# A change to a kernel

A Trainium2 kernel in raw Bass. Each change is traced through the code before it is run; then its result is given, and at the end why.

## The inputs

From the reference program:

~~~python
kernel_name = 'mk_lm_tower_d1_tok_ids1024_r4_69df43'
~~~

The reference program's inputs, by name, type and shape:

~~~text
x: int32 [32, 512]
L0_tok_W: float32 [256, 50257]
L0_attn_Win_f: float32 [1024, 256]
L0_attn_convw_f: float32 [512, 4]
L0_attn_convb_f: float32 [512]
L0_attn_Wx_f: float32 [80, 512]
L0_attn_Wdt_f: float32 [512, 16]
L0_attn_bdt_f: float32 [512]
L0_attn_Alog_f: float32 [512, 32]
L0_attn_Dp_f: float32 [512]
L0_attn_Wout_f: float32 [256, 512]
L0_attn_ln_g_f: float32 [256]
L0_attn_ln_b_f: float32 [256]
L0_attn_Win_b: float32 [1024, 256]
L0_attn_convw_b: float32 [512, 4]
L0_attn_convb_b: float32 [512]
L0_attn_Wx_b: float32 [80, 512]
L0_attn_Wdt_b: float32 [512, 16]
L0_attn_bdt_b: float32 [512]
L0_attn_Alog_b: float32 [512, 32]
L0_attn_Dp_b: float32 [512]
L0_attn_Wout_b: float32 [256, 512]
L0_attn_ln_g_b: float32 [256]
L0_attn_ln_b_b: float32 [256]
L0_attn_Wfuse: float32 [256, 512]
L0_attn_bfuse: float32 [256]
L0_ffn_ln1_weight: float32 [256]
L0_ffn_ln1_bias: float32 [256]
L0_ffn_ln2_weight: float32 [256]
L0_ffn_ln2_bias: float32 [256]
L0_ffn_qkv_weight: float32 [384, 256]
L0_ffn_proj_weight: float32 [256, 256]
L0_ffn_router_weight: float32 [256, 8]
L0_ffn_moe_w1: float32 [8, 256, 512]
L0_ffn_moe_w2: float32 [8, 512, 256]
~~~

## The kernel

This version passes the check below. Parts that the changes do not touch are left out, as marked.

~~~python
import numpy as np
from contextlib import ExitStack
import concourse.bass as bass
from concourse import mybir
F32 = mybir.dt.float32
F32R = mybir.dt.float32r
BF16 = mybir.dt.bfloat16
I32 = mybir.dt.int32
U32 = mybir.dt.uint32
ALU = mybir.AluOpType
ACT = mybir.ActivationFunctionType
AX_X = mybir.AxisListType.X
P = 128
# ... lines 14 to 19 left out
RK = 16
NX = 2 * NS + RK
DT_ROWS = (2 * NS, 3 * NS)
NXR = DT_ROWS[1] + RK
TAPS = 4
SEQ = 512
# ... lines 26 to 34 left out
def mamba_stage(nc, tok_ids, table, w, h1_dram):
    ctx = ExitStack()
    with ctx:
        def sb(name, shape, dt=F32):
            return ctx.enter_context(nc.sbuf_tensor(name, shape, dt))
        def sem(name):
            return ctx.enter_context(nc.semaphore(name))
# ... lines 42 to 60 left out
        ident = sb("ident", [P, P])
# ... lines 62 to 105 left out
        names = """c_tab cv xl_ok ld_win0 ld_win1 ld_w0 ld_w1 ld_ids prep_a win_ok split
# ... lines 107 to 109 left out
          fl_ok s_ps o_ps fo_ok sq_ok ss_ps rv_ok rr_ok f_ps fin_ok h1_st acc gt2 e_bc e_da e_tp e_h e_hc e_y""".split()
        S = {n: sem("m_" + n) for n in names}
# ... lines 112 to 122 left out
        def weights(eng, d):
# ... lines 124 to 133 left out
            for dst, name in ((convb, "convb"), (bdt, "bdt"), (dp, "Dp"), (lng, "ln_g")):
                eng.dma_start(dst[d][:], k[name]).then_inc(done, 16)
# ... lines 136 to 141 left out
        def _(sp):
# ... lines 143 to 151 left out
            def store_residual(s):
                sp.wait_ge(S["h0_ok"], s + 1)
                dst = h1_dram[bass.ds(s * SEQ, SEQ), :].rearrange("(j p) c -> p j c", p=P)
                sp.dma_start(dst, h0c[:, bass.ds(s % 2, 1)].squeeze(1)).then_inc(S["h1_st"], 16)
# ... lines 156 to 192 left out
        def _(pool):
# ... lines 194 to 199 left out
            pool.memset(ident[:], 0.0).then_inc(S["c_tab"], 1)
            pool.wait_ge(S["c_tab"], 4)
            pool.affine_select(out=ident[:], in_=ident[:], compare_op=ALU.not_equal, fill=1.0, base=0,
                               pattern=[[-1, P]], channel_multiplier=1).then_inc(S["c_tab"], 1)
            pool.wait_ge(S["c_tab"], 5)
            pool.affine_select(out=smask0[:], in_=ones[0:NS, :], compare_op=ALU.is_gt, fill=0.0, base=0,
# ... lines 206 to 234 left out
            def keep_residual(s):
# ... lines 236 to 239 left out
                pool.tensor_tensor(h0c[:, bass.ds(s % 2, 1)].squeeze(1), g[:],
                                   cvec[:].unsqueeze(1).to_broadcast([P, TT, DM]), ALU.add).then_inc(S["h0_ok"], 1)
            def add_rows(t, d, s):
# ... lines 243 to 247 left out
                dst = h1_dram[bass.ds(s * SEQ, SEQ), :].rearrange("(j p) c -> p j c", p=P)
                pool.dma_start(dst, fb[d][:], accum_op=ALU.add).then_inc(S["acc"], 16)
# ... lines 250 to 286 left out
        def _(act):
            weights(act, 1)
            def scan_weights():
# ... lines 290 to 295 left out
                for d in range(DIRS):
                    act.activation(amat[d][:], amat[d][:], ACT.Copy, scale=-1.0).then_inc(S["prep_a"], 1)
                act.wait_ge(S["prep_a"], 3 * DIRS)
            def row_var(t):
# ... lines 300 to 302 left out
                act.activation(r2[:], pss[:, 0:TT], ACT.Identity, bias=eps[:], scale=1.0 / DM).then_inc(S["rv_ok"], 1)
            def ln_apply(s):
# ... lines 305 to 307 left out
                for j in range(TT):
                    act.activation(xn[:, j, :], g[:, j, :], ACT.Identity, bias=shift[:, j:j + 1],
                                   scale=rstd[:, j:j + 1]).then_inc(S["xn_ok"], 1)
            def xt_copy(s):
                for k in range(KD):
                    act.wait_ge(S["xt_ps"], KD * s + k + 1)
                    act.activation(xt[0][:, k, :], pj[k][:], ACT.Copy).then_inc(S["xt_ok"], 1)
            def last_tap_and_bias(t, d, tiles):
                tap = TAPS - 1
                for m in tiles:
# ... lines 318 to 321 left out
                    act.activation(uc[d][:, m, :], pj[m][:], ACT.Identity, bias=convb[d][:, m:m + 1],
                                   scale=convw[d][:, m, tap:tap + 1]).then_inc(S["a_ok"], 1)
# ... lines 324 to 333 left out
            def xd_copy(t, d):
# ... lines 335 to 337 left out
                act.activation(xd[d][0:NXR, :], px[0:NXR, :], ACT.Copy).then_inc(S["xd_ok"], 1)
# ... lines 339 to 351 left out
            def softplus_exp(t, halves=range(NP)):
                for h in halves:
                    mm = slice(2 * h, 2 * h + 2)
# ... lines 355 to 357 left out
                    act.activation(y[:, mm, :], lg[:, mm, :], ACT.Exp, scale=-1.0).then_inc(S["y_ok"], 1)
            def softplus_sum(t, halves=range(NP)):
                for h in halves:
                    mm = slice(2 * h, 2 * h + 2)
# ... lines 362 to 364 left out
                    act.activation(wk[:, mm, :], y[:, mm, :], ACT.Identity, bias=1.0).then_inc(S["w_ok"], 1)
            def softplus_log(t, halves=range(NP)):
                for h in halves:
                    mm = slice(2 * h, 2 * h + 2)
                    act.wait_ge(S["w_ok"], NP * t + h + 1)
                    act.activation(lg[:, mm, :], wk[:, mm, :], ACT.Ln).then_inc(S["l_ok"], 1)
            def decays(t, d):
                for m in range(MD):
                    act.wait_ge(S["dt_ok"], t + 1)
                    act.activation(y[:, m, :], v[:, m, :], ACT.Exp, scale=amat[d][:, m, 0:1]).then_inc(S["da_ok"], 1)
            def project_copies(t):
                for k in range(KD):
# ... lines 377 to 380 left out
                    act.activation(fo[:, k, :], po[k][:], ACT.Copy).then_inc(S["fo_ok"], 1)
            def finish(t, d):
# ... lines 383 to 385 left out
                for j in range(TT):
                    act.wait_ge(S["f_ps"], 2 * t + j // 2 + 1)
                    act.activation(fb[d][:, j, :], po[j // 2][:, (j % 2) * DM:(j % 2 + 1) * DM], ACT.Copy,
                                   scale=r3[:, j:j + 1]).then_inc(S["fin_ok"], 1)
            def more_states(t, d):
                wait_apart(act, S["fl_ok"], 3 * t + 3)
                go = act.value_load(live[0:1, d:d + 1], min_val=0, max_val=1)
                with act.If(go > 0):
                    with act.Fori(1, NS) as n:
                        c = act.snap(act_count)
                        for m in range(MD):
                            act.wait_ge(S["e_h"], c * MD + m + 1)
                            act.wait_ge(S["h_ok"], MD * t + m + 1)
                            act.activation(y[:, m, :], v[:, m, :], ACT.Exp, scale=amat[d][:, m, bass.ds(n, 1)]
# ... lines 400 to 461 left out
        def _(pe):
            mm = nc.tensor.matmul
            pe.wait_ge(S["c_tab"], 5)
            def fused_bias():
                weights_in(pe)
                pe.wait_ge(S["rows_ok"], 1)
                for d in range(DIRS):
                    for k in range(KD):
                        mm(po[0][:, 0:DM], fo[:, 0, (d * KD + k) * P:(d * KD + k + 1) * P], wfus[d][:, k, :],
                           start=(d == 0 and k == 0), stop=False)
                mm(po[0][:, 0:DM], ones[0:1, :], bfus[:], start=False, stop=True).then_inc(S["ct_ok"], 1)
            def turn_x(s):
                pe.wait_ge(S["xn_ok"], TT * (s + 1))
                for k in range(KD):
                    if not (isinstance(s, int) and s == 0):
                        pe.wait_ge(S["vc_ok"], MD * (2 * s - 1) + k + 1)
                    for j in range(TT):
                        i = nc.tensor.transpose(pj[k][:, j * P:(j + 1) * P], xn[:, j, k * P:(k + 1) * P], ident[:])
                    i.then_inc(S["xt_ps"], 1)
            def in_proj(t, d, half, tiles):
                ps = ("u_ps", "z_ps")[half]
                for m in tiles:
# ... lines 484 to 489 left out
                    for k in range(KD):
                        for n, (wp, xp) in enumerate(PARTS):
                            i = mm(pj[m][:], win[d][wp][:, k, c:c + P], xt[xp][:, k, :],
                                   start=(k == 0 and n == 0), stop=(k == KD - 1 and n == 2))
                    i.then_inc(S[ps], 1)
            def x_dbl(t, d):
                if not (isinstance(t, int) and t == 0):
                    pe.wait_ge(S["fl_ok"], 3 * t)
                for m in range(MD):
                    pe.wait_ge(S["uc_ok"], MD * t + m + 1)
                    i = mm(px[0:NXR, :], wx[d][:, m, :], uc[d][:, m, :], start=(m == 0), stop=(m == MD - 1))
                i.then_inc(S["xd_ps"], 1)
            def dt_proj(t, d):
                pe.wait_ge(S["xd_ok"], t + 1)
                for m in range(MD):
                    pe.wait_ge(S["z_ok"], MD * t + m + 1)
                    rows = slice(DT_ROWS[m % 2], DT_ROWS[m % 2] + RK)
                    mm(pj[m][:], wdt[d][rows, m * P:(m + 1) * P], xd[d][rows, :], start=True, stop=True
                       ).then_inc(S["dt_ps"], 1)
            def dead_sums(t, d):
                pe.wait_ge(S["xm_ok"], t + 1)
                for m in range(MD):
                    i = mm(px[:, m:m + 1], wdta[d][2 * NS:NX, m * P:(m + 1) * P], xmax[2 * NS:NX, :],
                           start=True, stop=True)
                i.then_inc(S["qd_ps"], 1)
            def dead_count(t):
                pe.wait_ge(S["gt_ok"], 2 * t + 2)
                mm(px[:, 8:8 + MD], ones[:], dgt[:], start=True, stop=True).then_inc(S["cnt_ps"], 1)
            def state_sum(t):
# ... lines 519 to 523 left out
                mm(pss[:], smask0[:], bcp[:], start=True, stop=True).then_inc(S["s_ps"], 1)
            def out_proj(t, d):
                for k in range(KD):
                    if k == 0 and not (isinstance(t, int) and t == 0):
                        pe.wait_ge(S["fin_ok"], TT * t)
                    for m in range(MD):
                        pe.wait_ge(S["yz_ok"], NP * t + m // 2 + 1)
                        i = mm(po[k][:], wout[d][:, m, k * P:(k + 1) * P], yz[:, m, :],
                               start=(m == 0), stop=(m == MD - 1))
                    i.then_inc(S["o_ps"], 1)
            def row_squares(t, last=False):
# ... lines 535 to 537 left out
                for j in range(TT):
                    for k in range(KD):
                        i = mm(pss[:, j:j + 1], sq[:, k, j * P:(j + 1) * P], ones[:, 0:1],
                               start=(k == 0), stop=(k == KD - 1))
                i.then_inc(S["ss_ps"], 1)
            def fusion(t, d):
                pe.wait_ge(S["fo_ok"], KD * (t + 1))
                for h in range(2):
                    for jj in range(2):
                        j = 2 * h + jj
                        for k in range(KD):
                            i = mm(po[h][:, jj * DM:(jj + 1) * DM], fo[:, k, j * P:(j + 1) * P], wfus[d][:, k, :],
# ... lines 550 to 588 left out
        def _(dve):
# ... lines 590 to 639 left out
            def conv(t, d):
                for pair, n in ((0, 0), (0, 1), (0, 2), (1, 0), (1, 1), (1, 2)):
                    tap = TAPS - 2 - n
                    late, early = slice(n + 1, SEQ), slice(0, SEQ - n - 1)
                    to, of = (late, early) if d == 0 else (early, late)
                    for m in (2 * pair, 2 * pair + 1):
                        if n == 0:
                            dve.wait_ge(S["a_ok"], MD * t + m + 1)
                        else:
                            dve.wait_ge(S["cv"], PAD * MD * t + 6 * pair + 2 * (n - 1) + m % 2 + 1)
                        stt(uc[d][:, m, to], pj[m][:, of], convw[d][:, m, tap:tap + 1], uc[d][:, m, to],
                            ALU.mult, ALU.add).then_inc(S["cv"], 1)
            def bc_product(t, d):
                dve.wait_ge(S["xd_ok"], t + 1)
                if not (isinstance(t, int) and t == 0):
                    dve.wait_ge(S["s_ps"], t)
# ... lines 656 to 672 left out
            def pairs():
                return [(h, slice(2 * h, 2 * h + 2)) for h in range(NP)]
            def over_pair(row):
                return row.unsqueeze(1).to_broadcast([P, 2, SEQ])
            def softplus(t):
                for h, mm in pairs():
                    dve.wait_ge(S["w_ok"], NP * t + h + 1)
                    dve.wait_ge(S["l_ok"], NP * t + h + 1)
                    stt(wk[:, mm, :], wk[:, mm, :], 1.0, lg[:, mm, :], ALU.subtract, ALU.subtract
                        ).then_inc(S["g_ok"], 1)
                    dve.wait_ge(S["g_ok"], NP * t + h + 1)
                    tt(wk[:, mm, :], y[:, mm, :], wk[:, mm, :], ALU.subtract).then_inc(S["d0_ok"], 1)
# ... lines 685 to 687 left out
            def scan(t, d):
                step = slice(None) if d == 0 else slice(None, None, -1)
# ... lines 690 to 694 left out
            def dead_part(t, d):
                dve.wait_ge(S["s_ps"], t + 1)
                dve.wait_ge(S["fl_ok"], 3 * t + 2)
                for h, mm in pairs():
                    stt(qq[:, mm, :], over_pair(pss[:]), dall[:], v[:, mm, :], ALU.mult, ALU.mult
# ... lines 700 to 704 left out
            def outputs(t, d):
                dve.wait_ge(S["h_ok"], MD * (t + 1))
                tt(tp[:], tp[:], bb[d][:, 1, :].unsqueeze(1).to_broadcast([P, MD, SEQ]), ALU.mult
                   ).then_inc(S["hc_ok"], 1)
            def more_states(t, d):
                wait_apart(dve, S["fl_ok"], 3 * t + 3)
                go = dve.value_load(live[0:1, d:d + 1], min_val=0, max_val=1)
                step = slice(None) if d == 0 else slice(None, None, -1)
# ... lines 713 to 735 left out
            def sums(t):
                for h, mm in pairs():
                    dve.wait_ge(S["hc_ok"], t + 1)
                    dve.wait_ge(S["q2_ok"], MD * t + 2 * h + 2)
                    tt(tp[:, mm, :], tp[:, mm, :], qq[:, mm, :], ALU.add).then_inc(S["yv_ok"], 1)
            def gate(t, d):
# ... lines 742 to 744 left out
                for h, mm in pairs():
                    dve.wait_ge(S["yv_ok"], NP * t + h + 1)
                    tt(yz[:, mm, :], tp[:, mm, :], zs[d][:, mm, :], ALU.mult).then_inc(S["yz_ok"], 1)
# ... lines 748 to 753 left out
            bias_rows()
            xt_low(0)
            conv(0, 0)
            split_win(1)
            bc_product(0, 0)
            out_weights()
            dead_test(0, 0)
            dead_mask(0, 0)
            softplus(0)
            softplus_end(0)
            def slots(s):
                for d in range(DIRS):
                    t = 2 * s + d
                    conv(t + 1, 1 - d)
                    if d == 0:
                        ln_stats(s + 1)
                    dead_part(t, d)
                    scan(t, d)
                    bc_product(t + 1, 1 - d)
                    outputs(t, d)
                    more_states(t, d)
                    if d == 0:
                        xt_low(s + 1)
                    sums(t)
                    gate(t, d)
                    dead_test(t + 1, 1 - d)
                    softplus(t + 1)
                    dead_mask(t + 1, 1 - d)
                    softplus_end(t + 1)
            slots(0)
            with dve.Fori(1, NSEQ) as s:
                slots(s)
NCH = 32
BB = 16
NG = 4
NQ = 4
# ... lines 790 to 796 stand in the diff
V_BANK = (2, 3)
GD = NG * HD
TOP = 2
PAIR = 512
RING = 4
X_ROWS = NSEQ * SEQ + PAIR
XW = DM + 4
TOKEN, FIRST, AHEAD, SECOND = DM, DM + 1, DM + 2, DM + 3
PICKS = 14
ROUTES = 27
TABLES = 11 + NQ + 2 + 2 * NE + NQ
NT = NSEQ * SEQ // P
MASKED = -2.0 ** 127
def attention_stage(nc, w, h1_dram, out, xd_dram, both_all):
    ctx = ExitStack()
    with ctx:
        def sb(name, shape, dt=F32):
            return ctx.enter_context(nc.sbuf_tensor(name, shape, dt))
        wq = sb("a_wq", [P, KD, QT, P])
        wp = sb("a_wp", [P, 2, DM])
        wr = sb("a_wr", [P, KD, NE])
# ... lines 818 to 824 stand in the diff
        h1 = [sb(f"a_h1{i}", [P, TT, DM]) for i in range(RING)]
        stats = sb("a_stats", [P, TT, 6])
        mv = sb("a_mv", [P, TT, 2])
        ve = sb("a_ve", [P, 2, TT])
        rs1 = sb("a_rs1", [P, 2, TT])
        mean = sb("a_mean", [P, NCH * TT])
# ... lines 831 to 838 stand in the diff
        mx = sb("a_mx", [P, BB, NG])
        sm = sb("a_sm", [P, BB, NG])
        rs = sb("a_rs", [P, BB, NG])
        pt = sb("a_pt", [P, BB, P])
        ao = sb("a_ao", [P, 2, SEQ])
        fi = sb("a_fi", [P, TT, DM])
        hh = sb("a_hh", [P, TT, DM])
        bs = sb("a_bs", [P, TT, DM])
        st2 = sb("a_st2", [P, TT, 6])
        mv2 = sb("a_mv2", [P, TT, 2])
        ve2 = sb("a_ve2", [P, TT])
        rr2 = sb("a_rr2", [P, TT])
        x2t = sb("a_x2t", [P, KD, SEQ])
        lgc = sb("a_lgc", [P, TT, NE])
        expert = sb("a_expert", [P, NE])
        seen = sb("a_seen", [P, NE])
        ones = sb("a_ones", [P, P], BF16)
        before = sb("a_before", [P, P], BF16)
        top = sb("a_top", [P, TOP, TT])
        pick = [sb(f"a_pick{k}", [P, TT]) for k in range(TOP)]
        gap = sb("a_gap", [P, TT])
        odds = sb("a_odds", [P, TT])
        whole = sb("a_whole", [P, TT])
        first = sb("a_first", [P, TT])
        token = sb("a_token", [P, TT])
        flag = sb("a_flag", [P, TT, NE])
        rest = sb("a_rest", [P, TT, NE])
        hot = [sb(f"a_hot{k}", [P, TT, NE]) for k in range(TOP)]
        both = sb("a_both", [P, TT, NE], BF16)
        row = sb("a_row", [P, TT, NE])
        hrow = [sb(f"a_hrow{k}", [P, TT, NE]) for k in range(TOP)]
        dest = sb("a_dest", [P, TOP, TT])
        idx = sb("a_idx", [P, TOP, TT], I32)
        xs = [sb(f"a_xs{i}", [P, TT, XW]) for i in range(2)]
        A = [ctx.enter_context(nc.psum_tensor(f"a_pa{i}", [P, SEQ], F32)) for i in range(4)]
        B = [ctx.enter_context(nc.psum_tensor(f"a_pb{i}", [P, SEQ], F32)) for i in range(4)]
        names = """c0 ld_w ld_h0 ld_h1 ld_h2 ld_h3 st1 rq1 core_ok t1_ps lt_ok qk_ps qk_ok v_ps v_ok s_ps mx_ok
          sub_ok ex_ok su_ok rc_ok p_ok pt_ps pt_ok av_ps ao_ok pr_ps fi_ok hh_ok bs_ok st2 ve2 rr2 x2_ok t2_ps x2t_ok
          lg_ps lg_ok st_b rt rk_ps od_ok scat""".split()
        S = {n: ctx.enter_context(nc.semaphore("a_" + n)) for n in names}
        block = ctx.enter_context(nc.Block())
        def wait_apart(eng, *waits):
            waits = [(s, v if isinstance(v, int) else eng.to_reg(v)) for s, v in waits]
            eng.wait_ge(S["c0"], 1)
# ... lines 883 to 891 left out
        def _(sp):
            for dst, name in ((wq, "wq"), (wr, "wr")):
                src = w[name].rearrange("(k p) j e -> p k j e", p=P) if name == "wq" else \
                    w[name].rearrange("(k p) e -> p k e", p=P)
                sp.dma_start(dst[:], src).then_inc(S["ld_w"], 16)
# ... lines 897 to 899 left out
            def load(c):
                for j in range(TT):
                    sp.dma_start(h1[c % RING][:, j, :], h1_v[bass.ds(c * BB + 4 * j, 4), :, :]
                                 ).then_inc(S[f"ld_h{c % RING}"], 16)
            def results(c):
                for j in range(TT):
                    sp.dma_start(out_v[bass.ds(c * BB + 4 * j, 4), :, :], bs[:, j, :]).then_inc(S["st_b"], 16)
            def slot(c):
                if c > 0:
                    sp.wait_ge(S["bs_ok"], c)
                if c > 2:
                    sp.wait_ge(S["scat"], 16 * TT * TOP * (c - 2))
                if c + RING - 1 < NCH:
                    load(c + RING - 1)
                if c > 0:
                    results(c - 1)
            for c in range(RING - 1):
                load(c)
            for c in range(NCH + 1):
                slot(c)
            sp.wait_ge(S["st_b"], 16 * TT * NCH)
            for i in range(RING):
                sp.wait_ge(S[f"ld_h{i}"], 16 * TT * (NCH // RING))
        @block.gpsimd
        def _(pool):
            pool.memset(nh[:], -0.5).then_inc(S["c0"], 1)
            pool.wait_ge(S["c0"], 1)
            done = 1
            for tile, value in ((ident, 0.0), (cmask, 0.0), (vmask, 0.0), (gmask, 1.0)):
                pool.memset(tile[:], value).then_inc(S["c0"], 1)
                done += 1
                pool.wait_ge(S["c0"], done)
            pool.affine_select(out=gmask[:], in_=gmask[:], compare_op=ALU.is_ge, fill=0.0, base=0,
                               pattern=[[-HD, NG]], channel_multiplier=1).then_inc(S["c0"], 1)
            pool.wait_ge(S["c0"], done + 1)
            pool.affine_select(out=gmask[:], in_=gmask[:], compare_op=ALU.is_ge, fill=0.0, base=HD - 1,
                               pattern=[[HD, NG]], channel_multiplier=-1).then_inc(S["c0"], 1)
            pool.wait_ge(S["c0"], done + 2)
            done += 2
            pool.affine_select(out=ident[:], in_=ident[:], compare_op=ALU.not_equal, fill=1.0, base=0,
# ... lines 940 to 952 stand in the diff
                pool.memset(vmask[S_A * q:S_A * (q + 1), HD * q:HD * (q + 1)], 1.0).then_inc(S["c0"], 1)
                done += 1
                pool.wait_ge(S["c0"], done)
            pool.memset(ones[:], 1.0).then_inc(S["c0"], 1)
            pool.wait_ge(S["c0"], done + 1)
            pool.affine_select(out=before[:], in_=ones[:], compare_op=ALU.is_gt, fill=0.0, base=0,
                               pattern=[[1, P]], channel_multiplier=-1).then_inc(S["c0"], 1)
            pool.wait_ge(S["c0"], done + 2)
            done += 2
            for e in range(NE):
                pool.memset(expert[:, e:e + 1], float(e)).then_inc(S["c0"], 1)
                pool.wait_ge(S["c0"], done + 1)
                pool.memset(seen[:, e:e + 1], float(e * X_ROWS)).then_inc(S["c0"], 1)
                pool.wait_ge(S["c0"], done + 2)
                done += 2
            for q in range(NQ):
                pool.iota(token[S_A * q:S_A * (q + 1), :], [[4, TT]], base=q - BB, channel_multiplier=SEQ,
                          allow_small_or_imprecise_dtypes=True).then_inc(S["c0"], 1)
                pool.wait_ge(S["c0"], done + 1)
                done += 1
            assert done == TABLES
            def scales1(c):
                wait_apart(pool, (S["st1"], 2 * c + 2), (S["core_ok"], TT * c))
                pool.tensor_scalar(ve[:, 0, :], mv[:, :, 1], 1.0, EPS, ALU.mult, ALU.add).then_inc(S["rq1"], 1)
                pool.tensor_scalar(ve[:, 1, :], mv[:, :, 1], 1.0 + EPS, EPS * EPS, ALU.mult, ALU.add
                                   ).then_inc(S["rq1"], 1)
                pool.wait_ge(S["rq1"], 3 * c + 2)
                pool.tensor_tensor(rs1[:], ve[:], nh[:].unsqueeze(1).to_broadcast([P, 2, TT]), ALU.pow
                                   ).then_inc(S["rq1"], 1)
            def scales2(c):
                wait_apart(pool, (S["st2"], 2 * c + 2), (S["x2_ok"], TT * c))
                pool.tensor_scalar(ve2[:], mv2[:, :, 1], 1.0, EPS, ALU.mult, ALU.add).then_inc(S["ve2"], 1)
                pool.wait_ge(S["ve2"], c + 1)
                pool.tensor_tensor(rr2[:], ve2[:], nh[:], ALU.pow).then_inc(S["rr2"], 1)
            def per_row(tile, i):
                return tile[:, 4 * i:4 * i + 4, :].unsqueeze(3).to_broadcast([P, 4, NG, S_A])
            def normalise(c):
                for n, i in enumerate(BANKS):
# ... lines 991 to 993 left out
            def base(c):
# ... lines 995 to 997 left out
            def send(c, p):
                wait_apart(pool, (S["rt"], ROUTES * (c + 1)))
                for j in range(TT):
                    for k in range(TOP):
                        pool.indirect_dma_start(out=xd_dram, out_offset=bass.IndirectOffsetOnAxis(
                            ap=idx[:, k, j:j + 1].bitcast(U32), axis=0), in_=xs[p][:, j, :], in_offset=None
                            ).then_inc(S["scat"], 16)
            scales1(0)
            scales1(1)
            def slot(c, p):
                if not (isinstance(c, int) and c == 0):
                    scales2(c - 1)
                    base(c - 1)
                normalise(c)
                if c + 2 < NCH:
                    scales1(c + 2)
                if not (isinstance(c, int) and c < 2):
                    send(c - 2, p)
            slot(0, 0)
            slot(1, 1)
            for h in range(1, NCH // 2):
                slot(2 * h, 0)
                slot(2 * h + 1, 1)
            scales2(NCH - 1)
            base(NCH - 1)
            send(NCH - 2, 0)
            send(NCH - 1, 1)
            pool.wait_ge(S["scat"], 16 * TT * TOP * NCH)
        @block.scalar
        def _(act):
            act.wait_ge(S["ld_w"], 16 * 5)
            def lt_copy(c):
                for k in range(KD):
                    act.wait_ge(S["t1_ps"], KD * c + k + 1)
                    act.activation(lt[:, k, :], B[k][:], ACT.Identity, bias=lnb[:, 0, k:k + 1],
                                   scale=lnw[:, 0, k:k + 1]).then_inc(S["lt_ok"], 1)
            def q_copy(c, q):
# ... lines 1035 to 1048 stand in the diff
                each = B[2][GD:P, :].rearrange("p (b s) -> p b s", b=BB).unsqueeze(2)
                act.activation(vs[GD:P], each.to_broadcast([GD, BB, NG, S_A]), ACT.Copy).then_inc(S["qk_ok"], 1)
            def exp(c, n):
                i = BANKS[n]
                act.wait_ge(S["sub_ok"], 4 * c + n + 1)
                act.activation(ss[:, 4 * i:4 * i + 4], ss[:, 4 * i:4 * i + 4], ACT.Exp, scale=HD ** -0.5
                               ).then_inc(S["ex_ok"], 1)
            def pt_copy(c):
                for n, i in enumerate(BANKS):
                    act.wait_ge(S["pt_ps"], 4 * c + n + 1)
                    after(act, "av_ps", 4 * c)
                    act.activation(pt[:, 4 * i:4 * i + 4, :], A[i][:].rearrange("p (b n) -> p b n", b=4), ACT.Copy
                                   ).then_inc(S["pt_ok"], 1)
            def ao_copy(c):
                for n, i in enumerate(BANKS):
                    act.wait_ge(S["av_ps"], 4 * c + n + 1)
                    after(act, "pr_ps", 2 * c)
                    src = B[AV_BANK[n]][0:GD, :].rearrange("p (b q s) -> p q b s", b=4, q=NQ)
                    for h in range(2):
                        dst = ao[GD * h:GD * (h + 1), :, i * P:(i + 1) * P].rearrange("p q (b s) -> p q b s", b=4)
                        act.activation(dst, src[:, 2 * h:2 * h + 2], ACT.Copy).then_inc(S["ao_ok"], 1)
            def x2t_copy(c):
                for k in range(KD):
                    act.wait_ge(S["t2_ps"], KD * c + k + 1)
                    after(act, "lg_ps", c)
                    act.activation(x2t[:, k, :], A[2 + k][:], ACT.Identity, bias=lnb[:, 1, k:k + 1],
                                   scale=lnw[:, 1, k:k + 1]).then_inc(S["x2t_ok"], 1)
            def second_odds(c):
                act.wait_ge(S["rt"], ROUTES * c + PICKS)
                act.activation(odds[:], gap[:], ACT.Exp).then_inc(S["od_ok"], 1)
            act.wait_ge(S["c0"], TABLES)
            lt_copy(0)
            for q in range(NQ):
                q_copy(0, q)
            k_copy(0)
            vs_copy(0)
            lt_copy(1)
            def slot(c):
# ... lines 1087 to 1090 left out
                if c + 1 < NCH:
                    for q in range(NQ):
# ... lines 1093 to 1109 left out
                slot(2 * h)
                slot(2 * h + 1)
            x2t_copy(NCH - 1)
            second_odds(NCH - 2)
            second_odds(NCH - 1)
        @block.tensor
        def _(pe):
            mm = nc.tensor.matmul
            pe.wait_ge(S["ld_w"], 16 * 5)
            pe.wait_ge(S["c0"], TABLES)
            def values_before(c, ahead):
                return min(c + ahead + 1, NCH)
            def turn1(c):
                pe.wait_ge(S["core_ok"], TT * (c + 1))
                for k in range(KD):
                    if k == 0:
                        after(pe, "ao_ok", 8 * (c - 1))
                        after(pe, "qk_ok", QK * c)
                    for j in range(TT):
                        i = nc.tensor.transpose(B[k][:, j * P:(j + 1) * P], core[:, j, k * P:(k + 1) * P], ident[:])
                    i.then_inc(S["t1_ps"], 1)
            def qk(c):
                pe.wait_ge(S["lt_ok"], KD * (c + 1))
                for t in range(QT):
                    if t == 2:
                        after(pe, "v_ok", 2 * c - 1)
                    for k in range(KD):
                        i = mm(B[t][:], wq[:, k, t, :], lt[:, k, :], start=(k == 0), stop=(k == KD - 1))
                    i.then_inc(S["qk_ps"], 1)
            def turn_v(c):
                for i in range(2):
                    for bb_ in range(8):
                        b = 8 * i + bb_
                        rows = vs[GD:P, b].rearrange("p g s -> p (g s)")
                        n = nc.tensor.transpose(B[V_BANK[i]][:, bb_ * GD:(bb_ + 1) * GD], rows, ident[GD:P, GD:P])
                    n.then_inc(S["v_ps"], 1)
# ... lines 1146 to 1158 stand in the diff
                    if n < KD:
                        after(pe, "x2t_ok", KD * (c - 1) + n + 1)
                    for b in range(4):
                        o = nc.tensor.transpose(A[i][:, b * P:(b + 1) * P],
                                                ss[:, 4 * i + b, :, :].rearrange("p g t -> p (g t)"), ident[:])
                    o.then_inc(S["pt_ps"], 1)
            def products(c):
                for n, i in enumerate(BANKS):
                    if n == 0:
# ... lines 1168 to 1174 stand in the diff
                            pe.wait_ge(S["rt"], ROUTES * (c - 2) + PICKS + 2)
                    elif c + 1 < NCH:
                        pe.wait_ge(S["qk_ok"], QK * (c + 2))
                    pe.wait_ge(S["pt_ok"], 4 * c + n + 1)
                    for b in range(4):
                        o = mm(B[AV_BANK[n]][0:GD, b * P:(b + 1) * P], vb[:, 4 * i + b, :], pt[:, 4 * i + b, :],
                               start=True, stop=True)
                    o.then_inc(S["av_ps"], 1)
            def project(c):
                for n, j in enumerate(BANKS):
                    pe.wait_ge(S["ao_ok"], 8 * c + 2 * n + 2)
                    for q in range(2):
                        o = mm(A[j // 2][:, (j % 2) * DM:(j % 2 + 1) * DM], ao[:, q, j * P:(j + 1) * P], wp[:, q, :],
                               start=(q == 0), stop=(q == 1))
                    if n % 2:
                        o.then_inc(S["pr_ps"], 1)
            def turn2(c, p, last=False):
                pe.wait_ge(S["x2_ok"], TT * (c + 1))
                if not last:
                    pe.wait_ge(S["sub_ok"], 4 * (c + 1) + 2)
                for k in range(KD):
                    for j in range(TT):
                        i = nc.tensor.transpose(A[2 + k][:, j * P:(j + 1) * P], xs[p][:, j, k * P:(k + 1) * P],
                                                ident[:])
                    i.then_inc(S["t2_ps"], 1)
            def router(c):
                pe.wait_ge(S["x2t_ok"], KD * (c + 1))
                pe.wait_ge(S["v_ok"], 2 * values_before(c, 1))
                for j in range(TT):
                    for k in range(KD):
                        i = mm(B[3][:, j * NE:(j + 1) * NE], x2t[:, k, j * P:(j + 1) * P], wr[:, k, :],
                               start=(k == 0), stop=(k == KD - 1))
                i.then_inc(S["lg_ps"], 1)
            def ranks(c):
                pe.wait_ge(S["rt"], ROUTES * c + PICKS)
                pe.wait_ge(S["v_ok"], 2 * values_before(c, 2))
                for j in range(TT + 1):
                    out = B[3][:, (TT + j) * NE:(TT + j + 1) * NE]
                    for i in range(j):
                        n = mm(out, ones[:], both[:, i, :], start=(i == 0), stop=(j == TT and i == TT - 1))
                    if j < TT:
                        n = mm(out, before[:], both[:, j, :], start=(j == 0), stop=True)
# ... lines 1217 to 1247 left out
        def _(dve):
# ... lines 1249 to 1268 left out
            def v_copy(c):
                for i in range(2):
                    dve.wait_ge(S["v_ps"], 2 * c + i + 1)
                    after(dve, "av_ps", 4 * c)
                    tt(vb[:, 8 * i:8 * i + 8, :], B[V_BANK[i]][:].rearrange("p (b n) -> p b n", b=8),
                       vmask[:].unsqueeze(1).to_broadcast([P, 8, NG * HD]), ALU.mult).then_inc(S["v_ok"], 1)
            def less_max(c, banks):
                for n in banks:
                    i = BANKS[n]
                    each = A[i][:].rearrange("p (b g t) -> p b g t", b=4, g=NG)
                    dve.wait_ge(S["s_ps"], 4 * c + n + 1)
                    nc.vector.tensor_reduce(mx[:, 4 * i:4 * i + 4, :], each, AX_X, ALU.max).then_inc(S["mx_ok"], 1)
                    dve.wait_ge(S["mx_ok"], 4 * c + n + 1)
                    after(dve, "pt_ps", 4 * c)
                    tt(ss[:, 4 * i:4 * i + 4], each,
                       mx[:, 4 * i:4 * i + 4, :].unsqueeze(3).to_broadcast([P, 4, NG, S_A]), ALU.subtract
                       ).then_inc(S["sub_ok"], 1)
            def sums(c):
                for n, i in enumerate(BANKS):
# ... lines 1288 to 1297 left out
            def add_projection(c):
                for n, i in enumerate((1, 0)):
# ... lines 1300 to 1302 left out
                    tt(hh[:, 2 * i:2 * i + 2, :], A[i][:].rearrange("p (j e) -> p j e", j=2),
                       fi[:, 2 * i:2 * i + 2, :], ALU.add).then_inc(S["hh_ok"], 1)
            def stats2(c):
                for n, j in enumerate(BANKS):
# ... lines 1307 to 1321 left out
            def keep_logits(c):
# ... lines 1323 to 1325 left out
                nc.vector.tensor_copy(lgc[:], B[3][:, 0:TT * NE].rearrange("p (j e) -> p j e", j=TT)
                                      ).then_inc(S["lg_ok"], 1)
            def per_token(col):
                return col.unsqueeze(2).to_broadcast([P, TT, NE])
            def per_expert(tile):
                return tile[:].unsqueeze(1).to_broadcast([P, TT, NE])
            def pick_experts(c):
# ... lines 1333 to 1335 left out
                for k in range(TOP):
# ... lines 1337 to 1347 left out
                    if k == 0:
                        stt(rest[:], hot[0][:], MASKED, lgc[:], ALU.mult, ALU.add).then_inc(S["rt"], 1)
# ... lines 1350 to 1354 left out
            def next_rows(c):
                dve.wait_ge(S["rk_ps"], c + 1)
                tt(row[:], B[3][:, TT * NE:2 * TT * NE].rearrange("p (j e) -> p j e", j=TT), per_expert(seen), ALU.add
                   ).then_inc(S["rt"], 1)
                dve.wait_ge(S["rt"], ROUTES * c + PICKS + 1)
                tt(seen[:], seen[:], B[3][:, 2 * TT * NE:(2 * TT + 1) * NE], ALU.add).then_inc(S["rt"], 1)
            def place(c, p):
# ... lines 1362 to 1371 left out
                ts(token[:], token[:], float(BB), None, ALU.add).then_inc(S["rt"], 1)
# ... lines 1373 to 1383 left out
            dve.wait_ge(S["c0"], TABLES)
# ... lines 1385 to 1429 left out
HALF = 256
HT = HALF // P
MAX_PAIRS = NSEQ * SEQ // PAIR
def routing_stage(nc, both_all, expert, kept, plan):
    ctx = ExitStack()
    with ctx:
        def sb(name, shape, dt=F32):
            return ctx.enter_context(nc.sbuf_tensor(name, shape, dt))
        block_shape = [P, NTILE, NE]
        ident = sb("r_ident", [P, P])
        same = sb("r_same", [P, P])
# ... lines 1441 to 1456 left out
        S = {n: ctx.enter_context(nc.semaphore("r_" + n)) for n in "tab rows seq tot_ok counted few_ok kept_ps".split()}
        block = ctx.enter_context(nc.Block())
        @block.gpsimd
        def _(pool):
            n = 0
            for tile, value in ((ident, 0.0), (same, 0.0), (later, 0.0), (below, 0.0), (ones, 1.0)):
# ... lines 1463 to 1465 left out
            pool.affine_select(out=ident[:], in_=ident[:], compare_op=ALU.not_equal, fill=1.0, base=0,
# ... lines 1467 to 1469 left out
            for q in range(4):
                rows = slice(S_A * q, S_A * (q + 1))
                for g in range(4):
                    cols = slice(S_A * g, S_A * (g + 1))
                    pool.tensor_copy(same[rows, cols], ident[rows, rows]).then_inc(S["tab"], 1)
                    n += 1
                    pool.wait_ge(S["tab"], n)
                    if q >= g:
                        pool.tensor_scalar(later[rows, cols], ident[rows, rows], -1.0, None, ALU.mult
# ... lines 1479 to 1481 left out
                    pool.affine_select(out=below[rows, cols], in_=ones[rows, cols], compare_op=ALU.is_gt, fill=0.0,
                                       base=0, pattern=[[1, S_A]], channel_multiplier=-1).then_inc(S["tab"], 1)
# ... lines 1484 to 1487 left out
        def _(pe):
            pe.wait_ge(S["tab"], TABLES_R)
            flat = both_all[:].rearrange("p t e -> p (t e)")
            for i in range(2):
                cols = slice(SEQ * i, SEQ * (i + 1))
# ... lines 1493 to 1500 left out
        def _(dve):
# ... lines 1502 to 1504 left out
            for e in range(NE):
                nc.vector.memset(expert[:, e:e + 1], float(e)).then_inc(S["rows"], 1)
                nc.vector.memset(row0[:, e:e + 1], float(e * X_ROWS)).then_inc(S["rows"], 1)
            for i in range(MAX_PAIRS - 1):
                nc.vector.memset(steps[:, i:i + 1], float(PAIR * (i + 1))).then_inc(S["rows"], 1)
            dve.wait_ge(S["rows"], 2 * NE + MAX_PAIRS - 1)
# ... lines 1511 to 1522 left out
            for i in range(2):
                part = ps_part[i][:].rearrange("p (t e) -> p t e", e=NE)
                rows = rank[:, half * i:half * (i + 1), :]
                tt(rows, rows, part, ALU.add).then_inc(S["seq"], 1)
                n += 1
            dve.wait_ge(S["seq"], n)
            tt(rank[:], rank[:], ps_base[:, 0, :].unsqueeze(1).to_broadcast(block_shape), ALU.add).then_inc(S["seq"], 1)
# ... lines 1530 to 1537 left out
            tt(over[:], ps_base[:, 1, :].unsqueeze(2).to_broadcast(shape), steps[:].unsqueeze(1).to_broadcast(shape),
# ... lines 1539 to 1555 left out
def expert_stage(nc, w1_dram, w2_dram, lnw_dram, xd_dram, out, plan, expert, kept):
    ctx = ExitStack()
    with ctx:
        def sb(name, shape, dt=F32):
            return ctx.enter_context(nc.sbuf_tensor(name, shape, dt))
        ident = sb("e_ident", [P, P])
# ... lines 1562 to 1580 left out
        names = """c0 zeroed zst ld_w0 ld_w1 hi_ok w1_ok w2_ok ld_x0 ld_x1 t_ps xf_ok xt_ok split f1_ps af_ok a_ok f2_ps y_ok st0 st1
          slot_ok part_ok share_ok to_ok""".split()
        S = {n: ctx.enter_context(nc.semaphore("e_" + n)) for n in names}
        block = ctx.enter_context(nc.Block())
        def wait_apart(eng, *waits):
            waits = [(S[s], v if isinstance(v, int) else eng.to_reg(v)) for s, v in waits]
            eng.wait_ge(S["c0"], 1)
            for semaphore, value in waits:
                eng.wait_ge(semaphore, value)
        def experts(eng, name, turn, weights=None, weights_ahead=None):
            done = eng.alloc_register(name)
            eng.reg_mov(done, 0)
            with eng.Fori(0, NE // 2) as pair:
                for i in range(2):
                    e = 2 * pair + i
                    turns = eng.value_load(plan[0:1, 0, bass.ds(e, 1)], min_val=1, max_val=MAX_PAIRS)
                    if weights:
                        weights(pair, i, eng.snap(done))
                    with eng.Fori(0, turns) as c:
                        turn(pair, i, c, eng.snap(done))
                        eng.reg_add(done, done, 1)
                    if weights_ahead:
                        weights_ahead(pair, i)
            return eng.snap(done)
        @block.sync
        def _(sp):
# ... lines 1607 to 1614 left out
            def turn(pair, i, c, q):
                for n in range(2):
                    sp.wait_ge(S["t_ps"], 2 * q + n + 1)
                    sp.wait_ge(S["slot_ok"], 2 * q + n + 1)
                    rows = xd_dram[bass.ds((2 * pair + i) * X_ROWS + c * PAIR + n * HALF, HALF), :]
                    sp.dma_start(x[n][:], rows.rearrange("(p j) c -> p j c", p=P)).then_inc(S[f"ld_x{n}"], 16)
# ... lines 1621 to 1628 left out
        def _(pool):
            pool.memset(zero[:], 0.0).then_inc(S["zeroed"], 1)
            pool.wait_ge(S["zeroed"], 1)
            pool.iota(zero[:, :, TOKEN], [[1, PAIR // P]], base=NSEQ * SEQ, channel_multiplier=PAIR // P,
                      allow_small_or_imprecise_dtypes=True).then_inc(S["zeroed"], 1)
            pool.memset(ident[:], 0.0).then_inc(S["c0"], 1)
            pool.wait_ge(S["c0"], 1)
            pool.affine_select(out=ident[:], in_=ident[:], compare_op=ALU.not_equal, fill=1.0, base=0,
                               pattern=[[-1, P]], channel_multiplier=1).then_inc(S["c0"], 1)
# ... lines 1638 to 1646 left out
            def weights(pair, i, q):
                e = 2 * pair + i
                wait_apart(pool, ("w1_ok", e + 1), ("w2_ok", e + 1))
                pool.wait_ge(S["c0"], 2)
# ... lines 1651 to 1653 left out
            def turn(pair, i, c, q):
# ... lines 1655 to 1666 left out
        def _(pe):
            mm = nc.tensor.matmul
# ... lines 1669 to 1671 left out
            pe.wait_ge(S["c0"], 2)
            def transposes(n):
                for k in range(KD):
                    for j in range(HT):
                        i = nc.tensor.transpose(pt[n][:, k, j * P:(j + 1) * P], x[n][:, j, k * P:(k + 1) * P], ident[:])
# ... lines 1677 to 1684 left out
            def first_product(q, i):
                pe.wait_ge(S["xt_ok"], 2 * q + 4)
                for m in range(MF):
                    pe.wait_ge(S["af_ok"], 4 * q + m + 1)
                    for k in range(KD):
                        for s, (wp, xp) in enumerate(PARTS):
                            o = mm(p1[m][:], w1[i][wp][:, k, m * P:(m + 1) * P], xt[xp][:, k, :],
                                   start=(k == 0 and s == 0), stop=(k == KD - 1 and s == 2))
                    o.then_inc(S["f1_ps"], 1)
            def second_product(q, i):
                for n in range(2):
                    pe.wait_ge(S["y_ok"], HT * (2 * q + n + 1))
                    for j in range(HT):
                        for m in range(MF):
                            if n == 0 and j == 0:
                                pe.wait_ge(S["a_ok"], 4 * q + m + 5)
                            for s, (wp, ap) in enumerate(PARTS):
                                o = mm(p2[n][:, j, :], a[ap][:, m, (n * HT + j) * P:(n * HT + j + 1) * P],
                                       w2[i][wp][:, m, :], start=(m == 0 and s == 0), stop=(m == MF - 1 and s == 2))
                    o.then_inc(S["f2_ps"], 1)
            def turn(pair, i, c, q):
                pe.wait_ge(S["w1_ok"], 2 * pair + i + 1)
# ... lines 1707 to 1709 left out
                pe.wait_ge(S["w2_ok"], 2 * pair + i + 1)
# ... lines 1711 to 1713 left out
        def _(act):
# ... lines 1715 to 1719 left out
            def move(q, n):
                act.wait_ge(S["t_ps"], 2 * q + n + 3)
                act.wait_ge(S["xt_ok"], 2 * q + n + 1)
                for k in range(KD):
                    o = act.activation(xf[n][:, k, :], pt[n][:, k, :], ACT.Identity, bias=ln[:, 1, k:k + 1],
                                       scale=ln[:, 0, k:k + 1])
                o.then_inc(S["xf_ok"], 1)
            def weights_high(i, loads):
                act.wait_ge(S[f"ld_w{i}"], 32 * loads)
                act.activation(w1[i][0][:], w1s[i][:], ACT.Copy).then_inc(S["hi_ok"], 1)
                act.activation(w2[i][0][:], w2s[i][:], ACT.Copy).then_inc(S["hi_ok"], 1)
# ... lines 1731 to 1733 left out
            def weights(pair, i, q):
                act.wait_ge(S["f2_ps"], 2 * q + 2)
                weights_high(1 - i, pair + i + 1)
# ... lines 1737 to 1740 left out
            def y_out(q, n):
                act.wait_ge(S["f2_ps"], 2 * q + n + 3)
                act.wait_ge(S["share_ok"], 2 * q + n + 1)
                for j in range(HT):
                    act.activation(y[n][:, j, :], p2[n][:, j, :], ACT.Copy, scale=share[n][:, j:j + 1]
                                   ).then_inc(S["y_ok"], 1)
            def turn(pair, i, c, q):
# ... lines 1748 to 1756 left out
        def _(dve):
# ... lines 1758 to 1775 left out
            def split_x(q, n):
                dve.wait_ge(S["xf_ok"], 2 * q + n + 3)
                dve.wait_ge(S["f1_ps"], 4 * q + 1)
                half = slice(n * HALF, (n + 1) * HALF)
# ... lines 1780 to 1788 left out
            def weights_ahead(pair, i):
                dve.wait_ge(S["hi_ok"], 4 * pair + 2 * i + 3)
                tt(w1[1 - i][1][:], w1s[1 - i][:], w1[1 - i][0][:].bitcast(F32), ALU.subtract).then_inc(S["w1_ok"], 1)
            def weights(pair, i, q):
                dve.wait_ge(S["hi_ok"], 4 * pair + 2 * i + 2)
# ... lines 1794 to 1799 left out
            def turn(pair, i, c, q):
                for m in range(MF):
                    split_a(q, m)
                for n in range(2):
                    shares(q, n, 2 * pair + i)
# ... lines 1805 to 1807 left out
def build(nc, h, out):
    h1_dram = nc.dram_tensor("h1_rows", [NSEQ * SEQ, DM], F32).ap()
    xd_dram = nc.dram_tensor("expert_in", [NE * X_ROWS, XW], F32).ap()
# ... lines 1811 to 1822 left out
def mamba_layout(i):
    out = {}
    for d, suffix in enumerate("fb"):
# ... lines 1826 to 1839 left out
def attention_layout(i):
    f = "L0_ffn_"
    w = i[f + "qkv_weight"].reshape(NG, NQ + 2, HD, DM)
    ln = {n: np.stack([per_chunk(i[f + "ln1_" + n]), per_chunk(i[f + "ln2_" + n])], 1) for n in ("weight", "bias")}
    return dict(
        wq=w.transpose(3, 1, 0, 2).reshape(DM, QT, P),
        wp=i[f + "proj_weight"].reshape(DM, NG, 2, 2, HD).transpose(2, 1, 4, 3, 0).reshape(P, 2, DM),
# ... lines 1847 to 1869 left out
~~~

## The check

Each version is built for the chip and then run in the instruction-level simulator with its race detector on. The run must end, and the outputs must be finite and agree with the reference within bounds. A version can fail by a data race, a semaphore race, a deadlock, NaN or inf, wrong values, a read of memory that it has not written, or a refusal by the build. The simulator fills memory that was never written with NaN and refuses most reads of bytes that still belong to an earlier tile.

## Change 1, to the kernel above

~~~diff
--- before.py
+++ after.py
@@ -790,7 +790,7 @@
 HD = 16
 S_A = 32
 NE = 8
-QK = NQ + NG + 1
+QK = 2 * NQ + 2 * NG + 1
 QT = 3
 BANKS = (2, 3, 0, 1)
 AV_BANK = (0, 1, 3, 2)
@@ -818,7 +818,9 @@
         lnw = sb("a_lnw", [P, 2, KD])
         lnb = sb("a_lnb", [P, 2, KD])
         ident = sb("a_ident", [P, P])
-        cmask = sb("a_cmask", [P, S_A])
+        cmask = sb("a_cmask", [S_A, S_A], BF16)
+        crow = sb("a_crow", [S_A, NQ, S_A], BF16)
+        ccol = sb("a_ccol", [S_A, 4 * NG, S_A], BF16)
         vmask = sb("a_vmask", [P, NG * HD])
         gmask = sb("a_gmask", [GD, NG])
         nh = sb("a_nh", [P, TT])
@@ -831,8 +833,8 @@
         r1 = sb("a_r1", [P, NCH * TT])
         core = sb("a_core", [P, TT, DM])
         lt = sb("a_lt", [P, KD, SEQ])
-        qt = sb("a_qt", [GD + S_A, BB, NQ, S_A])
-        kb = sb("a_kb", [GD + S_A, BB, NG, S_A])
+        qt = sb("a_qt", [2 * GD, BB // 2, NQ, S_A])
+        kb = sb("a_kb", [2 * GD, BB // 2, NG, S_A])
         vs = sb("a_vs", [P, BB, NG, S_A])
         vb = sb("a_vb", [P, BB, NG * HD])
         ss = sb("a_ss", [P, BB, NG, S_A])
@@ -940,13 +942,11 @@
                                pattern=[[-1, P]], channel_multiplier=1).then_inc(S["c0"], 1)
             pool.wait_ge(S["c0"], done + 1)
             done += 1
-            rows = slice(GD, GD + S_A)
-            pool.affine_select(out=cmask[rows, :], in_=cmask[rows, :], compare_op=ALU.is_ge, fill=MASKED, base=0,
+            pool.affine_select(out=cmask[:], in_=cmask[:], compare_op=ALU.is_ge, fill=MASKED, base=0,
                                pattern=[[-1, S_A]], channel_multiplier=1).then_inc(S["c0"], 1)
             pool.wait_ge(S["c0"], done + 1)
-            for n, (tile, of) in enumerate(((kb, cmask[rows, :]), (qt, ident[rows, rows]))):
-                pool.tensor_copy(tile[rows].rearrange("p b g t -> p (b g) t"),
-                                 of.unsqueeze(1).to_broadcast([S_A, BB * NG, S_A])).then_inc(S["c0"], 1)
+            for n, (tile, of, times) in enumerate(((ccol, cmask[:], 4 * NG), (crow, ident[0:S_A, 0:S_A], NQ))):
+                pool.tensor_copy(tile[:], of.unsqueeze(1).to_broadcast([S_A, times, S_A])).then_inc(S["c0"], 1)
                 pool.wait_ge(S["c0"], done + 2 + n)
             done += 3
             for q in range(NQ):
@@ -1035,14 +1035,18 @@
                 act.wait_ge(S["qk_ps"], QT * c + q // 2 + 1)
                 after(act, "s_ps", 4 * c)
                 rows = slice(GD * (q % 2), GD * (q % 2 + 1))
-                act.activation(qt[0:GD, :, q, :], B[q // 2][rows, :].rearrange("p (b s) -> p b s", b=BB), ACT.Copy
-                               ).then_inc(S["qk_ok"], 1)
+                each = B[q // 2][rows, :].rearrange("p (i h b s) -> p h i b s", i=2, h=2, s=S_A)
+                for h in range(2):
+                    dst = qt[GD * h:GD * (h + 1), :, q, :].rearrange("p (i b) s -> p i b s", i=2)
+                    act.activation(dst, each[:, h], ACT.Copy).then_inc(S["qk_ok"], 1)
             def k_copy(c):
                 act.wait_ge(S["qk_ps"], QT * (c + 1))
                 after(act, "s_ps", 4 * c)
+                each = B[2][0:GD, :].rearrange("p (i h b s) -> p h i b s", i=2, h=2, s=S_A)
                 for g in range(NG):
-                    act.activation(kb[0:GD, :, g, :], B[2][0:GD, :].rearrange("p (b s) -> p b s", b=BB), ACT.Copy,
-                                   scale=gmask[:, g:g + 1]).then_inc(S["qk_ok"], 1)
+                    for h in range(2):
+                        dst = kb[GD * h:GD * (h + 1), :, g, :].rearrange("p (i b) s -> p i b s", i=2)
+                        act.activation(dst, each[:, h], ACT.Copy, scale=gmask[:, g:g + 1]).then_inc(S["qk_ok"], 1)
             def vs_copy(c):
                 act.wait_ge(S["qk_ps"], QT * (c + 1))
                 after(act, "v_ps", 2 * c)
@@ -1146,13 +1150,20 @@
             def scores(c):
                 pe.wait_ge(S["qk_ok"], QK * (c + 1))
                 after(pe, "pt_ok", 4 * c)
-                for n, i in enumerate(BANKS):
-                    if n == 2:
+                for pair in (1, 0):
+                    if pair == 0:
                         after(pe, "hh_ok", 2 * c)
+                    for h in range(2):
+                        mm(A[2 * pair + h][:], crow[:].rearrange("p q s -> p (q s)"),
+                           ccol[:].rearrange("p b t -> p (b t)"), start=True, stop=False)
                     for b in range(4):
-                        o = mm(A[i][:, b * P:(b + 1) * P], qt[:, 4 * i + b].rearrange("p q s -> p (q s)"),
-                               kb[:, 4 * i + b].rearrange("p g t -> p (g t)"), start=True, stop=True)
-                    o.then_inc(S["s_ps"], 1)
+                        for h in range(2):
+                            rows = slice(GD * h, GD * (h + 1))
+                            o = mm(A[2 * pair + h][:, b * P:(b + 1) * P],
+                                   qt[rows, 4 * pair + b].rearrange("p q s -> p (q s)"),
+                                   kb[rows, 4 * pair + b].rearrange("p g t -> p (g t)"), start=False, stop=(b == 3))
+                            if b == 3:
+                                o.then_inc(S["s_ps"], 1)
             def turn_p(c):
                 for n, i in enumerate(BANKS):
                     pe.wait_ge(S["p_ok"], 4 * c + n + 1)
@@ -1168,7 +1179,7 @@
                         pe.wait_ge(S["v_ok"], 2 * (c + 1))
                     if n < 2:
                         if c + 1 < NCH:
-                            pe.wait_ge(S["qk_ok"], QK * (c + 1) + 2 * n + 2)
+                            pe.wait_ge(S["qk_ok"], QK * (c + 1) + 4 * n + 4)
                     elif n == 2:
                         after(pe, "lg_ok", c)
                         if not (isinstance(c, int) and c < 2):
~~~

### Trace

1. Hunks in order.
 - `QK` goes from NQ+NG+1 = 9 to 17.
 - `cmask` becomes [32,32] BF16. New BF16 tables are `crow` [32,4,32] and `ccol` [32,16,32].
 - `qt` and `kb` go from [96,16,4,32] to [128,8,4,32].
 - The pool now fills `ccol` and `crow` instead of rows 64..95 of `kb` and `qt`.
 - `q_copy` and `k_copy` write two partition halves, with two `qk_ok` increments for each q or g.
 - `scores` writes a mask matmul per bank, then K=64 matmuls alternating between row halves.
 - `products` waits `QK*(c+1)+4*n+4`.

2. `c0` count. Pool increments run nh 1, four memsets 5, gmask 7, ident 8, cmask 9, then the two copies 10 and 11. The waits are `done + 1` = 9 and `done + 2 + n` = 10, 11. `done += 3` gives 11, which matches the 11 in `TABLES`, so the assert holds. Each pool read of an earlier pool write has a wait before it, including `ident[0:S_A, 0:S_A]`, whose affine_select is awaited first.

3. Are the tables right in BF16? `cmask[s,t]` is 0 where s >= t and -2^127 elsewhere. Both are exact in BF16, and so are 0 and 1. The product sum_s' crow[s',(q,s)]·ccol[s',(b,g,t)] gives cmask[s,t] at row q*32+s for all 16 (b,g) blocks, 512 columns in all. The old rows 64..95 added the same term. Zero times -2^127 is zero, and the sum with a score stays finite. A BF16 affine_select already exists for `before`. Both matmul operands are BF16. The reads follow `pe.wait_ge(S["c0"], TABLES)`.

4. Space. `qt` and `kb` fall from 8192 to 4096 bytes per partition each, while the new tables cost 256 + 1024 bytes. The total shrinks.

5. Item mapping. B columns split as (i h b s) with sizes 2,2,4,32, so an item is 8i+4h+b. It lands in partition half h at slot 4i+b. `scores` reads `qt[rows, 4*pair+b]` into `A[2*pair+h]` column block b. For pair 1, h 1, b 2 the slot is 6 and the item is 8+4+2 = 14. Bank 3 block 2 is item 4·3+2 = 14 under the consumers' `4 * i` indexing. For pair 0, h 0, b 0 it is item 0, bank 0. The last, pair 1 h 1 b 3, is item 15. The mapping holds.

6. Operand forms of the copies. The source view is p,i,b,s with element steps 256, 32, 1. The destination has steps 512, 128, 1. Both have three free dims and partitions come from dim 0. Input partitions 0..63 to output 64..127 has a precedent in `ao_copy`, which copies `B[...][0:GD]` to `ao[GD*h:...]`. The scale `gmask[:, g:g+1]` covers the same 64 partitions as its input. All 128 partitions of `qt` and `kb` are written for each q or g: 4·2 copies each, eight slots each. No unwritten byte is read.

7. `qk_ok` counts. Per chunk: q 8, k 8, vs 1, total 17 = `QK`. `scores(0)` waits 17, `scores(31)` waits 544. In `products(c)`, n=0 overwrites B[AV_BANK[0]] = B[0], whose readers are q=0,1 of chunk c+1, giving 4 increments: 4·0+4 = 4. n=1 overwrites B[1], read by q=2,3: 8 = 4·1+4. n=3 takes `QK * (c + 2)`, the full chunk. `turn1` waits `QK*c`. Unseen waits on this semaphore cannot be checked; the seen ones all agree.

8. Is `qt` overwritten while matmuls read it? `after(act, "s_ps", 4*c)` covers all four increments of chunk c-1. The last increment is on the last matmul, and matmuls complete in program order. This closes the reuse of both halves.

9. `s_ps` order. Pair 1 increments first for bank 2, then bank 3; pair 0 then gives banks 0 and 1. That equals `BANKS` = (2,3,0,1), so `less_max` waiting `4*c+n+1` sees its own bank finished. While DVE reads bank 2, the PE may still write bank 3, a different bank. The `hh_ok` wait now precedes the masks for A[0] and A[1], so their writes stay behind it. A[2] and A[3] remain behind `pt_ok` 4c as before. No wait was dropped and none was moved earlier than its increment's source, so no cycle arises.

10. Accumulation. The mask matmul has `start=True` over all 512 columns of its bank, which clears and then sets every bit on all four quadrants. The four later matmuls use `start=False` on disjoint blocks, so each adds once. No second start hits that bank before it is read. The stop flag falls only on b=3; the Trainium skill's PSUM page says last_mm has no observable effect on hardware, though it does not say how a simulator treats blocks 0..2.

11. Row tiles in one bank. Within the alternating loop, half 0 writes only A[2·pair] and half 1 only A[2·pair+1], so concurrent halves never share a bank. The exception is the handoff: the mask for A[2·pair+1] uses partitions 0..31, and b=0, h=1 uses partitions 64..127 in the same bank with no semaphore. Can they overlap? The b=0, h=0 matmul lies between them and uses rows 0..63, which overlap the mask's rows, so it streams after the mask has streamed. The TensorE page states that matmuls start and finish in program order, so h=1 cannot start before that one. Accumulation order therefore holds. Whether the tail of the mask's drain meets the first h=1 write is not excluded by a semaphore, and the PSUM page warns that different row tiles may not access one bank at once. This stays the one open risk.

12. Weighing. Mapping, mask values, counts, bits and waits all agree. The riskiest new access is the h=1 matmul into A[2·pair+1] behind a mask from row tile 0. What it leans on is the interposed `b`=0, `h`=0 matmul and program-order completion. The forecast is a pass, with a PSUM bank conflict reported between those two matmuls as the chief alternative.

Verdict before the run: it passes the check (chance of passing: 66 in 100).

### Result

The version passed the check. It also gave the right result on a Trainium2 chip.

## Why change 1 passed

A near version failed with a data race:

~~~text
PsumBankConflict: PSUM bank conflict (core 0): PE WRITE(a_pa2) and the earlier PE WRITE(a_pa2) both use PSUM bank 2, partitions 0-31, and nothing orders them: the earlier instruction is PE instruction #5883 and engine PE is only synchronized with PE instructions through #5873. PSUM collision: two Tensor Engine matmuls from different row tiles (stationary operands at SBUF partitions 0 and 64, tiling mode 64x128) write the same PSUM bank quadrant (partitions 0-127 and 0-127) without ordering. The PE array runs different row tiles of one tiling mode concurrently; on trn2 this is NRT error 1004 (PSUM_COLLISION) at 4 or more fp32 columns per matmul and silently wrong sums at 1-2 columns.
[cut]
~~~

From that version to this one:

~~~diff
--- before.py
+++ after.py
@@ -1036,15 +1036,16 @@
                 after(act, "s_ps", 4 * c)
                 rows = slice(GD * (q % 2), GD * (q % 2 + 1))
-                each = B[q // 2][rows, :].rearrange("p (b h s) -> p h b s", h=2, s=S_A)
+                each = B[q // 2][rows, :].rearrange("p (i h b s) -> p h i b s", i=2, h=2, s=S_A)
                 for h in range(2):
-                    act.activation(qt[GD * h:GD * (h + 1), :, q, :], each[:, h], ACT.Copy).then_inc(S["qk_ok"], 1)
+                    dst = qt[GD * h:GD * (h + 1), :, q, :].rearrange("p (i b) s -> p i b s", i=2)
+                    act.activation(dst, each[:, h], ACT.Copy).then_inc(S["qk_ok"], 1)
             def k_copy(c):
                 act.wait_ge(S["qk_ps"], QT * (c + 1))
                 after(act, "s_ps", 4 * c)
-                each = B[2][0:GD, :].rearrange("p (b h s) -> p h b s", h=2, s=S_A)
+                each = B[2][0:GD, :].rearrange("p (i h b s) -> p h i b s", i=2, h=2, s=S_A)
                 for g in range(NG):
                     for h in range(2):
-                        act.activation(kb[GD * h:GD * (h + 1), :, g, :], each[:, h], ACT.Copy,
-                                       scale=gmask[:, g:g + 1]).then_inc(S["qk_ok"], 1)
+                        dst = kb[GD * h:GD * (h + 1), :, g, :].rearrange("p (i b) s -> p i b s", i=2)
+                        act.activation(dst, each[:, h], ACT.Copy, scale=gmask[:, g:g + 1]).then_inc(S["qk_ok"], 1)
             def vs_copy(c):
                 act.wait_ge(S["qk_ps"], QT * (c + 1))
@@ -1150,14 +1151,18 @@
                 pe.wait_ge(S["qk_ok"], QK * (c + 1))
                 after(pe, "pt_ok", 4 * c)
-                for n, i in enumerate(BANKS):
-                    if n == 2:
+                for pair in (1, 0):
+                    if pair == 0:
                         after(pe, "hh_ok", 2 * c)
-                    mm(A[i][:], crow[:].rearrange("p q s -> p (q s)"), ccol[:].rearrange("p b t -> p (b t)"),
-                       start=True, stop=False)
+                    for h in range(2):
+                        mm(A[2 * pair + h][:], crow[:].rearrange("p q s -> p (q s)"),
+                           ccol[:].rearrange("p b t -> p (b t)"), start=True, stop=False)
                     for b in range(4):
-                        rows = slice(GD * (b % 2), GD * (b % 2 + 1))
-                        o = mm(A[i][:, b * P:(b + 1) * P], qt[rows, 2 * i + b // 2].rearrange("p q s -> p (q s)"),
-                               kb[rows, 2 * i + b // 2].rearrange("p g t -> p (g t)"), start=False, stop=True)
-                    o.then_inc(S["s_ps"], 1)
+                        for h in range(2):
+                            rows = slice(GD * h, GD * (h + 1))
+                            o = mm(A[2 * pair + h][:, b * P:(b + 1) * P],
+                                   qt[rows, 4 * pair + b].rearrange("p q s -> p (q s)"),
+                                   kb[rows, 4 * pair + b].rearrange("p g t -> p (g t)"), start=False, stop=(b == 3))
+                            if b == 3:
+                                o.then_inc(S["s_ps"], 1)
             def turn_p(c):
                 for n, i in enumerate(BANKS):
~~~

The easiest place to break was `scores`, where K=64 matmuls now take their stationary rows from partition 0 and from partition 64. The near version sent both into one bank: `rows = slice(GD * (b % 2), GD * (b % 2 + 1))` wrote `A[i]`, so `b`=0 and `b`=1 were different row tiles on the same bank with no wait between them. The message names such a pair, stationary operands at partitions 0 and 64, mode 64x128, both writing a_pa2. The PSUM page of the Trainium skill and the message give the same rule: different row tiles of one tiling mode may not write one bank quadrant unordered.

This version ties the half to the bank: `mm(A[2 * pair + h][:, b * P:(b + 1) * P]` with `rows = slice(GD * h, GD * (h + 1))`. Half 0 writes only banks 0 and 2, half 1 only banks 1 and 3. The regrouped copies, `"p (i h b s) -> p h i b s"`, put item 8i+4h+b at half h, slot 4i+b, so bank 2·pair+h still holds its four items.

The mask matmul has 32 contraction rows, against 64 for the products. It is likely in another tiling mode, outside the rule as worded. The near version issued the mask into the same bank too, and its message names the two 64-row tiles.

The trace in hindsight. The forecast was right. Step 11 decided it: "half 0 writes only A[2·pair] and half 1 only A[2·pair+1]". Steps 5, 7 and 9 close the mapping, the 17 increments per chunk and the bank order 2, 3, 0, 1; these recount correctly. Step 11 left the mask against the first `h`=1 matmul open and leaned on issue order. It did not use the words "of one tiling mode" of the rule, which likely exclude a 32-row mask against a 64-row product. The clean check shows the checker does not report that pair, and the chip run gave the right result. The doubt in step 10 over `stop` falling only at `b`=3 is settled likewise.

To carry over. When a matmul is split over row halves of the array to run concurrently, check for every bank quadrant that all unordered matmuls of that tiling mode writing it start at the same stationary partition, and that the operand copies were regrouped so each bank still gets its own items.
